# A change to a kernel

A Trainium2 kernel in raw Bass. Each change is traced through the code before it is run; then its result is given, and at the end why.

## The inputs

The reference program's inputs, by name, type and shape:

~~~text
L0_attn_x: float32 [4, 256, 256]
L0_attn_Wq: float32 [128, 256]
L0_attn_Wk: float32 [128, 256]
L0_attn_Wv: float32 [256, 256]
L0_attn_Wog: float32 [256, 256]
L0_attn_Wig: float32 [8, 256]
L0_attn_big: float32 [8]
L0_attn_Wfg: float32 [8, 256]
L0_attn_bfg: float32 [8]
L0_attn_gamma: float32 [8, 32]
L0_attn_Wout: float32 [256, 256]
L0_ffn_router_w: float32 [16, 256]
L0_ffn_expert_bias: float32 [16]
L0_ffn_gate_proj: float32 [16, 256, 224]
L0_ffn_up_proj: float32 [16, 256, 224]
L0_ffn_down_proj: float32 [16, 224, 256]
L1_attn_Wq: float32 [128, 256]
L1_attn_Wk: float32 [128, 256]
L1_attn_Wkg1: float32 [16, 256]
L1_attn_Wkg2: float32 [128, 16]
L1_attn_bkg2: float32 [128]
L1_attn_Wv: float32 [256, 256]
L1_attn_Wg: float32 [256, 256]
L1_attn_bg: float32 [256]
L1_attn_Wo: float32 [256, 256]
L1_ffn_gate_weight: float32 [32, 256]
L1_ffn_gate_up_proj: float32 [32, 192, 256]
L1_ffn_down_proj: float32 [32, 256, 96]
L1_ffn_layer_alpha: float32 []
~~~

## The kernel

This version passes the check below. Parts that the changes do not touch are left out, as marked.

~~~python
import itertools
from contextlib import ExitStack
import concourse.bass as bass
from concourse import mybir
ALU = mybir.AluOpType
ACT = mybir.ActivationFunctionType
F32 = mybir.dt.float32
F32R = mybir.dt.float32r
BF16 = mybir.dt.bfloat16
U32 = mybir.dt.uint32
I32 = mybir.dt.int32
AX_X = mybir.AxisListType.X
P = 128
BANK = 512
def build_kernel(nc, a, out):
    B, S, D = a["x"].shape
    T = B * S
    NT = T // P
    KD = D // P
    TB = S // P
    NH0 = 8
    DV0 = D // NH0
    DQ0 = P // NH0
    CAP = 15.0
    EPS_M = 1e-6
# ... lines 26 to 28 left out
    GATE_NORM = 16.0
    KSCALE = 128.0 ** -0.5
    EPS_G = 1e-5
    EPS_LN = 1e-5
    TAU = 0.05
    E0, I0 = a["gateup0"].shape[0], a["gateup0"].shape[2] // 2
    PAIR, QUAD = 2, 4
# ... lines 36 to 40 left out
    with ExitStack() as ctx:
        def sb(name, shape, dt=F32):
            return ctx.enter_context(nc.sbuf_tensor(name, shape, dt))
        def sem(name):
            return ctx.enter_context(nc.semaphore(name))
        PS = ctx.enter_context(nc.psum_tensor("PS", [P, 8, BANK], F32))
        def bank(n):
            return PS[:, n, :]
        TOP0 = 4
        SLOT_TILES = (T * TOP0 - E0) // P + E0
        TABLE = 48
        xg = nc.dram_tensor("xg", (SLOT_TILES * P, D), F32).ap()
        yg = nc.dram_tensor("yg", (SLOT_TILES * P, D), F32).ap()
        ident = sb("ident", [P, P])
        identb = sb("identb", [P, P], BF16)
        futb = sb("futb", [P, P], BF16)
# ... lines 57 to 76 left out
        chosen, onesb = zb[:, 0:NT * E0], zb[:, NT * E0:NT * E0 + P]
        tile_needs, tiles_to = [bg[:, c:c + n].bitcast(I32) for c, n in ((0, TABLE), (TABLE, E0))]
        XA = sb("XA", [P, NT, D])
        XB = sb("XB", [P, NT, D])
        XH = sb("XH", [P, KD, T], F32R)
        XL = sb("XL", [P, KD, T], F32R)
        HTH, HTL = XH, XL
        OGATE = sb("OGATE", [P, NT, D])
        HC = sb("HC", [P, NT, D])
        QT = sb("QT", [P, T])
        LT = QT[0:2 * (E0 + E1), :]
        VXC = NT * NH0 * (DV0 + 1)
        FA_WORDS = KD * T + KD * W0C + VXC + DV0 + 2 * T + KD * D + 2 * BANK
        SQ = sb("SQ", [P, 4, D])
        FA = sb("FA", [P, FA_WORDS])
        at = 0
        def take(n):
            nonlocal at
            at += n
            return FA[:, at - n:at]
        XT = take(KD * T).rearrange("p (k t) -> p k t", k=KD)
        W0T = take(KD * W0C).rearrange("p (k n) -> p k n", k=KD)
        VXF = take(VXC + DV0)
        VX = VXF[:, 0:VXC].rearrange("p (t h v) -> p t h v", t=NT, h=NH0)
        KTE = take(T)
        KTO = take(T)
        AOT = take(2 * BANK).rearrange("p (n c) -> p n c", n=2)
        WO0T = take(KD * D).rearrange("p (k n) -> p k n", k=KD)
        at = 0
        DEC = take(T)
        KT = take(T)
        STATE = take(2 * T).rearrange("p (s t) -> p s t", s=2)
        QS = take(2 * T).rearrange("p (s t) -> p s t", s=2)
        OT = take(KD * T).rearrange("p (k t) -> p k t", k=KD)
        GLA_WORDS = at
# ... lines 112 to 115 left out
        XG = FA[:, 2048:3072].rearrange("p (s d) -> p s d", s=4)
        YO = FA[:, 3072:4096].rearrange("p (s d) -> p s d", s=4)
        GT = FA[:, 4096:4096 + 20 * D].rearrange("p (s d) -> p s d", s=20)
        OSQ = [SQ[:].rearrange("p a d -> p (a d)"), QS[:, 0, :]]
        KG, KGL = OT[:, 0, :], OT[:, 1, :]
        MG = KD * 2 * I0
        MD = 2 * D
        SLOT = 2 * MG + 2 * MD
        EW3 = sb("EW3", [P, 2 * SLOT + max(2 * KD * W0C, 2 * KD * T)], F32R)
        RA = EW3[:, 2 * SLOT:]
# ... lines 126 to 128 left out
        VTH = RA[:, 0:KD * T].rearrange("p (k t) -> p k t", k=KD)
        VTL = RA[:, KD * T:2 * KD * T].rearrange("p (k t) -> p k t", k=KD)
# ... lines 131 to 138 left out
        WRT = sb("WRT", [P, KD, E0 + E1])
        WRC = E0 + E1
        WRS = sb("WRS", [P, KD, 2 * WRC], F32R)
        GI = sb("GI", [P, S])
        GF = sb("GF", [P, S])
        slots_f = GI[:, 0:NT * TOP0]
        etiles, elast, efirst = [GI[:, NT * TOP0 + n * E0:NT * TOP0 + (n + 1) * E0] for n in range(3)]
        NL = sb("NL", [P, S])
        AS = sb("AS", [P, S])
        MX = sb("MX", [P, S])
        rolled = NL[:, 0:P]
        NMH = sb("NMH", [P, S], F32R)
        NML = sb("NML", [P, S])
        NMD = sb("NMD", [P, 3 * P], F32R)
        BGH, BGL = NMH[0:1, 0:D], NMD[0:1, 0:D]
        ATF = sb("ATF", [P, 2, TB, P])
        EW = sb("EW", [P, 2, 3 * P])
        WW = sb("WW", [P, 3, 3 * P])
# ... lines 157 to 166 left out
        LG = sb("LG", [P, NT, E1])
        PR = sb("PR", [P, NT, E1])
        EQ = sb("EQ", [P, NT, E1])
# ... lines 170 to 178 left out
        CW = sb("CW", [P, NT, E1])
        EG = sb("EG", [P, 2, MG])
        ED = sb("ED", [P, 2, MD])
        round_mark = sb("round_mark", [P, 3])
        SIL = sb("SIL", [P, 2, 256])
        WEIGHTS = [WW[:, 0, :], WW[:, 1, :], WW[:, 2, :], SIL[:].rearrange("p a c -> p (a c)")[:, 0:3 * P]]
        MI = 3 * P
        HH = SQ[:].rearrange("p a d -> p (a d)")[:, 0:2 * MI].rearrange("p (s c) -> p s c", s=2)
        EHH = sb("EHH", [P, 2, MI], F32R)
        EHL = sb("EHL", [P, 2, MI], F32R)
# ... lines 189 to 307 left out
            def __init__(self, eng, s):
                self.eng, self.s, self.n = eng, s, 0
            def link(self, ins):
                ins.then_inc(self.s, 1)
                self.n += 1
                self.eng.wait_ge(self.s, self.n)
            def mark(self, ins):
                ins.then_inc(self.s, 1)
                self.n += 1
                return self.n
            def need(self, n):
                self.eng.wait_ge(self.s, n)
        def col(ap, n):
            return ap.unsqueeze(2).broadcast_to([P, ap.shape[1], n])
        def wait_past(eng, s, count):
            if not isinstance(count, int) or count > 0:
                eng.wait_ge(s, count)
        def wait_x(eng, n, t):
            eng.wait_ge(x_act if t // 2 % 2 else x_dve, n * (NT // 2) + 2 * (t // 4) + t % 2 + 1)
        class Moe:
            def __init__(self, n, E, I, pair, parts, chunks, top):
                self.n, self.E, self.I, self.pair, self.parts = n, E // (pair * parts), I * pair, pair, parts
                self.group = pair * parts
                self.top = top
                self.units = NT
                self.total = self.E * self.units
                self.body = 2 * self.units
                self.IC = chunks
                self.IP = self.I * parts // chunks
                self.gcols = KD * parts * 2 * self.I
                self.dcols = self.IC * D
            def part(self, u, j):
                return u * self.parts + (UP[self.n] - UB[self.n] * self.parts + j)
            def slot(self, e):
                w, c = W3[:, e % 3], self.IP
                return [EG[:, e % 2, :], w[:, 0:MG], w[:, MG:2 * MG], ED[0:c, e % 2, :], w[0:c, 2 * MG:2 * MG + MD],
                        w[0:c, 2 * MG + MD:SLOT]]
# ... lines 345 to 357 left out
        MOES = [Moe(0, E0, I0, 1, 1, 2, 4), Moe(1, E1, I1, PAIR, QUAD // PAIR, 3, 8)]
        UB = [0, 0, MOES[1].total]
        UP = [0, 0]
        EB = [0, MOES[0].E, MOES[0].E + MOES[1].E]
# ... lines 362 to 365 left out
            def step(pos, u, have_past):
                for j in range(max(m.parts, len(later))):
                    if j < m.parts:
                        now(pos, u, j)
                        if between is not None and not have_past and j == 0:
                            between(2 * pos)
                    if j < len(later):
                        fn, lag = later[j]
                        if have_past or pos >= lag:
                            fn((pos - lag) % m.body, u - lag)
                if between is not None and not have_past:
                    between(2 * pos + 1)
# ... lines 378 to 386 left out
        LN_BASE = (0, 1, 1 + NT // 2, 2 + NT // 2)
        SQUARES_AT = 12
        LATE_VALUES_AT = 1
        DISPATCH_AT = 7
        FLOOR_AT, EVAC_AT, TOKENS_AT = 2, 1, 4
        HEADS_AT, SQUARE_AT, SUMS_AT = (4, 5), (5, 6), (6, 7)
        HEAD_ORDER = (0, 3, 1, 2, 4, 7, 5, 6)
        block = ctx.enter_context(nc.Block())
        @block.sync
        def _(sp):
            sp.dma_start(XT, a["xT"].rearrange("(k p) t -> p k t", p=P)).then_inc(ld_xt, 16)
            sp.dma_start(W0T, a["w0T"].rearrange("(k p) n -> p k n", p=P)).then_inc(ld_w0, 16)
            consts = [(ident[:], a["ident"]), (identb[:], a["identb"]), (futb[:], a["futb"]),
                      (head_masks[:], a["head_masks"]), (gate_b[:], a["gate_b"]), (gamma[:], a["gamma"]),
                      (bias_r0[:], a["bias_r0"]), (alpha[:], a["alpha"]), (bkg[:], a["bkg"]), (bg[:], a["bg"]),
# ... lines 402 to 414 left out
            def load_expert(m, e, par, free_at):
                if free_at is not None:
                    sp.wait_ge(exp_split, free_at)
                gate_up, src = (a["gateup0"], a["down0"]) if m.n == 0 else (a["gateup1"], a["down1"])
                land_g, _, _, land_d, _, _ = m.buffers(par)
                sp.dma_start(land_g.rearrange("p (k c) -> p k c", k=KD),
                             gate_up[bass.ds(e, 1)].rearrange("o (k p) i -> p (o k) i", p=P)
                             ).then_inc(ld_exp[par], 16)
                sp.dma_start(land_d.rearrange("p (c d) -> p c d", d=D),
                             src[bass.ds(e, 1)].rearrange("o (c p) d -> p (o c) d", p=m.IP)
                             ).then_inc(ld_exp[par], 16)
            for m in MOES:
                load_expert(m, 0, 0, EB[1] if m.n else None)
                if m.n:
                    sp.wait_ge(s_done, DV1)
                load_expert(m, 1, 1, None)
                with sp.Fori(1, m.E // 2) as i:
                    for par in range(2):
                        load_expert(m, i * 2 + par, par, i * 2 + (EB[m.n] + par - 1))
            for t in range(NT):
                wait_x(sp, 3, t)
                sp.dma_start(outd[:, t, :], XA[:, t, :]).then_inc(stored, 16)
            sp.wait_ge(stored, 16 * NT)
        @block.gpsimd
        def _(pool):
            ch = Counter(pool, pool_chain)
            pool.dma_start(sel0[:], a["sel0"]).then_inc(ld_sel, 16)
            pool.dma_start(rep1[:], a["rep1"]).then_inc(ld_sel, 16)
            def split(hi, lo, src):
                ch.link(pool.tensor_scalar(hi, src, 1.0, 0.0, ALU.mult, ALU.add))
                return pool.tensor_tensor(lo, src, hi.bitcast(F32), ALU.subtract)
            pool.wait_ge(ld_w0, 16)
            pool.tensor_scalar(W0H[:, :, Q0:Q0 + 2 * P], W0T[:, :, Q0:Q0 + 2 * P], 1.0, 0.0, ALU.mult, ALU.add
                               ).then_inc(w0_hi, 1)
            pool.tensor_scalar(W0H[:, :, O0:O0 + D], W0T[:, :, O0:O0 + D], 1.0, 0.0, ALU.mult, ALU.add
                               ).then_inc(w0_hi, 1)
            ch.link(pool.memset(round_mark[:], 0.0))
            pool.wait_ge(ld_const, 16 * 15)
            pool.wait_ge(ld_wo0, 16)
            for k in range(KD):
                ch.link(pool.tensor_scalar(WO0T[:, k, :], WO0T[:, k, :], gamma[:, k:k + 1], 0.0, ALU.mult, ALU.add))
            split(WO0H[:], WO0L[:], WO0T).then_inc(w_split, 1)
            pool.wait_ge(ld_wr, 16)
            split(WRS[:, :, 0:WRC], WRS[:, :, WRC:2 * WRC], WRT[:]).then_inc(w_split, 1)
            pool.wait_ge(v_centred, 2)
            split(W1H[:], W1L[:], W1T).then_inc(w_split, 1)
            pool.wait_ge(ld_wo1, 16)
            split(WO1H[:], WO1L[:], WO1T).then_inc(w_split, 1)
            def split_expert(m, par, loaded, free_at, ordinal):
                pool.wait_ge(ld_exp[par % 2], loaded)
                if free_at is not None:
                    pool.wait_ge(dn_done, free_at)
                pool.tensor_tensor(round_mark[:, 0:1], round_mark[:, 1:2], round_mark[:, 2:3], ALU.add)
                g, gh, gl, d, dh, dl = m.buffers(par)
                pool.tensor_scalar(gh, g, 1.0, 0.0, ALU.mult, ALU.add).then_inc(pool_chain, 1)
                pool.tensor_scalar(dh, d, 1.0, 0.0, ALU.mult, ALU.add).then_inc(pool_chain, 1)
                pool.wait_ge(pool_chain, ordinal * 2 + (chained + 2))
                pool.tensor_tensor(gl, g, gh.bitcast(F32), ALU.subtract)
                pool.tensor_tensor(dl, d, dh.bitcast(F32), ALU.subtract
                                   ).then_inc(exp_split, 1)
            chained = ch.n
            loads = 16 * 2
            m = MOES[0]
            for e in range(3):
                if e == 2:
                    pool.wait_ge(vo_mm, NT)
                split_expert(m, e, loads * (e // 2 + 1), None, e)
            pool.tensor_tensor(round_mark[:, 0:1], round_mark[:, 1:2], round_mark[:, 2:3], ALU.add).then_inc(gu_split, 3)
            ch.n += 6
            for t in range(NT):
                pool.wait_ge(hc_ready, t + 1)
                pool.tensor_tensor(OGATE[:, t, :], OGATE[:, t, :], HC[:, t, :], ALU.mult).then_inc(og_ready, 1)
            split(BGH, BGL, bg[:]).then_inc(w_split, 1)
            chained = ch.n - 6
            pool.wait_ge(xg_zero, 16)
            pool.wait_ge(slots_ready, 1)
            for t in range(NT):
                wait_x(pool, 0, t)
                for k in range(TOP0):
                    n = t * TOP0 + k
                    pool.indirect_dma_start(
                        out=xg, out_offset=bass.IndirectOffsetOnAxis(ap=slots[:, n:n + 1], axis=0),
                        in_=XB[:, t, :], in_offset=None).then_inc(scattered, 16)
            pool.wait_ge(tables_ready, 1)
            for e in range(3, m.E):
                free_at = pool.value_load(tiles_to[0:1, e - 3:e - 2], min_val=1, max_val=SLOT_TILES)
                g, gh, gl, d, dh, dl = m.slot(e)
                pool.wait_ge(ld_exp[e % 2], loads * (e // 2 + 1))
                pool.wait_ge(sgu_done, free_at)
                pool.tensor_tensor(round_mark[:, 0:1], round_mark[:, 1:2], round_mark[:, 2:3], ALU.add)
                pool.tensor_scalar(gh, g, 1.0, 0.0, ALU.mult, ALU.add).then_inc(pool_chain, 1)
                pool.wait_ge(pool_chain, chained + 2 * e + 1)
                pool.tensor_tensor(gl, g, gh.bitcast(F32), ALU.subtract).then_inc(gu_split, 1)
                pool.wait_ge(tiles_done, free_at)
                pool.tensor_tensor(round_mark[:, 0:1], round_mark[:, 1:2], round_mark[:, 2:3], ALU.add)
                pool.tensor_scalar(dh, d, 1.0, 0.0, ALU.mult, ALU.add).then_inc(pool_chain, 1)
                pool.wait_ge(pool_chain, chained + 2 * e + 2)
                pool.tensor_tensor(dl, d, dh.bitcast(F32), ALU.subtract).then_inc(exp_split, 1)
            for r in range(4):
                pool.wait_ge(yg_st[r], 16 * len(range(r, SLOT_TILES, 4)))
            for t in range(NT):
                if t >= 5:
                    pool.wait_ge(back_used, t - 4)
                for k in range(TOP0):
                    n = t * TOP0 + k
                    pool.indirect_dma_start(
                        out=GT[:, n % 20, :], out_offset=None, in_=yg,
                        in_offset=bass.IndirectOffsetOnAxis(ap=slots[:, n:n + 1], axis=0)).then_inc(back_ld[t % 5], 16)
            m = MOES[1]
            had = loads * (EB[1] // 2)
            pool.wait_ge(tiles_done, SLOT_TILES)
            pool.wait_ge(q_ready, 4)
            g, gh, gl, d, dh, dl = m.buffers(0)
            done = chained + 2 * EB[1]
            for v in range(DV1):
                pool.wait_ge(s_done, v + 1)
                if v >= 2:
                    pool.wait_ge(qs_used, v - 1)
                c = slice(BANK if v == DV1 - 1 else 0, T)
                pool.tensor_tensor(QS[:, v % 2, c], STATE[:, v % 2, c], QT[:, c], ALU.mult).then_inc(qs_done, 1)
                if v == 1:
                    pool.wait_ge(ld_exp[0], had + loads)
                    pool.tensor_scalar(gh, g, 1.0, 0.0, ALU.mult, ALU.add).then_inc(pool_chain, 1)
                if v == 3:
                    pool.tensor_scalar(dh, d, 1.0, 0.0, ALU.mult, ALU.add).then_inc(pool_chain, 1)
                if v in (5, 7):
                    pool.wait_ge(pool_chain, done + 1)
                    c = slice((v - 5) // 2 * m.gcols // 2, (v - 3) // 2 * m.gcols // 2)
                    pool.tensor_tensor(gl[:, c], g[:, c], gh[:, c].bitcast(F32), ALU.subtract)
                if v == 9:
                    pool.wait_ge(pool_chain, done + 2)
                    pool.tensor_tensor(dl, d, dh.bitcast(F32), ALU.subtract).then_inc(exp_split, 1)
            pool.wait_ge(weights_ready, 2)
            split_expert(m, 1, had + loads, None, EB[1] + 1)
            with pool.Fori(1, m.E // 2) as i:
                for par in range(2):
                    split_expert(m, par, i * loads + (had + loads),
                                 i * m.body + (UB[1] + (par + 1) * m.units - m.body), i * 2 + (EB[1] + par))
        @block.scalar
        def _(act):
            ch = Counter(act, act_chain)
            warmed = itertools.count()
            def warm(func):
                c = next(warmed)
                act.activation(act_scratch[:, c:c + 1], ident[:, 0:1], func)
            act.wait_ge(ld_xt, 16)
            for k in range(KD):
# ... lines 562 to 567 left out
            ch.link(act.activation(GF[:], bank(1)[:, 0:S], ACT.Tanh, bias=gate_bs[:, 1:2], scale=1.0 / CAP))
            ch.link(act.activation(GF[:], GF[:], ACT.Exp, scale=-CAP))
            act.activation(GF[:], GF[:], ACT.Ln, bias=1.0).then_inc(soft_done, 1)
            act.wait_ge(qk_mm, 2)
# ... lines 572 to 578 left out
            act.wait_ge(nl_ready, 1)
            act.activation(NL[:], NL[:], ACT.Exp).then_inc(floor_ready, 1)
            act.wait_ge(at_ready, 1)
            def square(t):
                act.wait_ge(hc_ready, t + 1)
                if t >= 4:
                    act.wait_ge(sq_read, t - 3)
                act.activation(SQ[:, t % 4, :], HC[:, t, :], ACT.Square).then_inc(sq_done, 1)
            for u in range((B + 1) * NH0):
                b, h = u // NH0, u % NH0
                if b < B:
# ... lines 590 to 592 left out
                    c = 32 * b + HEAD_ORDER[h]
                    act.activation(EW[:, u % 2, 0:S], bank(u % 2)[:, 0:S], ACT.Exp, bias=ATF[:, 0, 0, c:c + 1])
                    act.activation(EW[:, u % 2, S:S + P], bank(u % 2)[:, S:S + P], ACT.Exp,
                                   bias=ATF[:, 0, 1, c:c + 1]).then_inc(e_ready, 1)
                if b >= 1 and h == EVAC_AT:
# ... lines 598 to 603 left out
            def head_rstd(n, nh):
                warm(ACT.Sqrt)
                act.wait_ge(var_ready, n + 1)
                act.activation(hr[:, :, 0:nh], hr[:, :, 0:nh], ACT.Sqrt).then_inc(rstd_ready, 1)
            def hi_parts(n, dst):
                for p in range(NT // 2):
                    act.wait_ge(tp_done, n * (NT // 2) + p + 1)
                    act.activation(dst[:, :, p * 2 * P:(p + 1) * 2 * P].rearrange("p k (t c) -> p t k c", t=2),
                                   bank(p).rearrange("p (t k c) -> p t k c", t=2, k=KD), ACT.Copy).then_inc(hi_done, 1)
            def layernorm(n, dst):
                warm(ACT.Sqrt)
                act.wait_ge(ln_var, LN_BASE[n] + 1)
                act.activation(rstd[:], rv[:], ACT.Sqrt).then_inc(ln_rstd, 1)
                act.wait_ge(ln_bias, LN_BASE[n] + 1)
                for t in range(NT):
                    if t // 2 % 2:
                        act.activation(dst[:, t, :], bank(4 + t // 2)[:, (t % 2) * D:(t % 2 + 1) * D], ACT.Identity,
                                       bias=nb[:, t:t + 1], scale=rstd[:, t:t + 1]).then_inc(x_act, 1)
                warm(ACT.Exp)
            def evacuate_logits(n):
                act.wait_ge(rt_mm, 3 * n + 1)
                act.activation(LT[:, 0:BANK], bank(0)[0:2 * WRC, :], ACT.Copy).then_inc(lt_read, 1)
            def router_exp(n, E):
                act.wait_ge(rt_max, n + 1)
                act.activation(PR[:, :, 0:E], LG[:, :, 0:E], ACT.Exp).then_inc(rt_exp, 1)
                warm(ACT.Silu)
            def moe_act(m):
                IP, I = m.IP, m.I
                def silu(pos, u, j):
                    s, q = (pos * m.parts + j) % 2, m.part(u, j)
                    act.wait_ge(gu_done, q + 1)
                    wait_past(act, h_ready, q - 1)
                    act.activation(SIL[:, s, 0:I], bank(s)[:, 0:I], ACT.Silu).then_inc(sil_done, 1)
                def hi(pos, u):
                    s = pos % 2
                    act.wait_ge(ht_done, u + 1)
                    wait_past(act, dn_done, u - 1)
                    act.activation(EHH[0:IP, s, 0:m.IC * P], bank(2 + s)[0:IP, 0:m.IC * P], ACT.Copy).then_inc(hhi_done, 1)
                run_units(act, m, silu, [(hi, 1)])
            def load_tile(i):
                act.dma_start(XG[:, i % 4, :], xg[i * P:(i + 1) * P, :]).then_inc(xg_ld[i % 4], 16)
            def store_tile(i):
                act.wait_ge(y_evac, i + 1)
                act.dma_start(yg[i * P:(i + 1) * P, :], YO[:, i % 4, :]).then_inc(yg_st[i % 4], 16)
            def sparse_act():
                I, IP, IC, N = MOES[0].I, MOES[0].IP, MOES[0].IC, SLOT_TILES
                def tokens_hi(i):
                    act.wait_ge(sx_tp, i + 1)
                    c = slice((i % 8) * P, (i % 8 + 1) * P)
                    act.activation(XH[:, :, c], bank(2 + i % 2)[:, 0:D].rearrange("p (k c) -> p k c", k=KD), ACT.Copy
                                   ).then_inc(sx_hi, 1)
                act.wait_ge(scattered, 16 * NT * TOP0)
                for i in range(3):
                    load_tile(i)
                tokens_hi(0)
                for i in range(N + 3):
                    if i + 1 < N:
                        tokens_hi(i + 1)
                    if i + 3 < N:
                        if i >= 1:
                            act.wait_ge(sx_tp, i)
                        load_tile(i + 3)
                    if i < N:
                        act.wait_ge(sgu_done, i + 1)
                        if i >= 2:
                            act.wait_ge(sh_ready, i - 1)
                        act.activation(SIL[:, i % 2, 0:I], bank(i % 2)[:, 0:I], ACT.Silu).then_inc(ssil_done, 1)
                    if 0 <= i - 1 < N:
                        v = i - 1
                        act.wait_ge(sht_done, v + 1)
                        if v >= 2:
                            act.wait_ge(tiles_done, v - 1)
                        act.activation(EHH[0:IP, v % 2, 0:IC * P], bank(4 + v % 2)[0:IP, 0:IC * P], ACT.Copy
                                       ).then_inc(shh_done, 1)
                    if 0 <= i - 3 < N:
                        store_tile(i - 3)
                    if 0 <= i - 2 < N:
                        v = i - 2
                        act.wait_ge(tiles_done, v + 1)
                        if v >= 4:
                            act.wait_ge(yg_st[v % 4], 16 * (v // 4))
                        act.activation(YO[:, v % 4, :], bank(6 + v % 2)[:, 0:D], ACT.Copy).then_inc(y_evac, 1)
            def layernorm_pairs(dst, hi):
                warm(ACT.Sqrt)
                for p in range(NT // 2):
                    two = slice(2 * p, 2 * p + 2)
                    act.wait_ge(ln_var, 1 + p + 1)
                    act.activation(rstd[:, two], rv[:, two], ACT.Sqrt).then_inc(ln_rstd, 1)
                    if p % 2:
                        act.wait_ge(ln_bias, 1 + p + 1)
                        for t in (2 * p, 2 * p + 1):
                            act.activation(dst[:, t, :], XB[:, t, :], ACT.Identity, bias=nb[:, t:t + 1],
                                           scale=rstd[:, t:t + 1]).then_inc(x_act, 1)
                    act.wait_ge(tp_done, 2 * (NT // 2) + p + 1)
                    act.activation(hi[:, :, p * 2 * P:(p + 1) * 2 * P].rearrange("p k (t c) -> p t k c", t=2),
                                   bank(p).rearrange("p (t k c) -> p t k c", t=2, k=KD), ACT.Copy).then_inc(hi_done, 1)
                warm(ACT.Exp)
            head_rstd(0, NH0)
            hi_parts(0, HTH)
            layernorm(0, XB)
            hi_parts(1, XH)
            evacuate_logits(0)
            router_exp(0, E0)
            sparse_act()
            layernorm_pairs(XA, XH)
            for hf in range(2):
                act.wait_ge(g_mm, hf + 1)
                act.activation(KGL[0:16, hf * BANK:(hf + 1) * BANK], bank(4 + hf)[0:16, :], ACT.Copy).then_inc(z_ready, 1)
            def value_hi(k, b0):
                for hf in range(2):
                    act.wait_ge(vt_mm, 2 * k + hf + 1)
                    act.activation(VTH[:, k, hf * BANK:(hf + 1) * BANK], bank(b0 + hf), ACT.Copy).then_inc(vt_hi, 1)
            value_hi(0, 0)
            halves = [slice(hf * BANK, (hf + 1) * BANK) for hf in range(2)]
            for hf in range(2):
                act.wait_ge(kg_abs, hf + 1)
                exps = ch.mark(act.activation(KGL[:, halves[hf]], KGL[:, halves[hf]], ACT.Exp, scale=-1.0))
            ch.need(exps)
            for hf in range(2):
                act.activation(KGL[:, halves[hf]], KGL[:, halves[hf]], ACT.Ln, bias=1.0).then_inc(kg_ln, 1)
            warm(ACT.Exp)
            for hf in range(2):
                act.wait_ge(g_mm, 5 + hf)
                act.activation(KT[:, hf * BANK:(hf + 1) * BANK], bank(2 + hf), ACT.Copy, scale=KSCALE).then_inc(k_ready, 1)
            for hf in range(2):
                act.wait_ge(kg_log_sigmoid, hf + 1)
                act.activation(DEC[:, halves[hf]], KG[:, halves[hf]], ACT.Exp, scale=1.0 / GATE_NORM
                               ).then_inc(dec_ready, 1)
            for hf in range(2):
                act.wait_ge(g_mm, 7 + hf)
                act.activation(QT[:, hf * BANK:(hf + 1) * BANK], bank(4 + hf), ACT.Copy).then_inc(q_ready, 1)
            value_hi(1, 6)
            for p in range(NT // 2):
                act.wait_ge(og_mm, p + 1)
                act.activation(OGATE[:, 2 * p:2 * p + 2, :], bank(6 + p % 2).rearrange("p (t d) -> p t d", t=2),
                               ACT.Silu).then_inc(og_silu, 1)
            for k, hf in ((0, 0), (0, 1), (1, 0)):
                act.wait_ge(qs_used, (k + 1) * DV1 // 2)
                c = slice(hf * BANK, (hf + 1) * BANK)
                act.activation(OT[:, k, c], bank(4 + 2 * k + hf), ACT.Copy).then_inc(ot_evac, 1)
                act.activation(OSQ[k][:, c], bank(4 + 2 * k + hf), ACT.Square).then_inc(osq_act, 1)
            head_rstd(1, NH1)
            hi_parts(3, HTH)
            layernorm(2, XB)
            hi_parts(4, XH)
            evacuate_logits(1)
            router_exp(1, E1)
            moe_act(MOES[1])
            layernorm(3, XA)
        @block.vector
        def _(dve):
            ch = Counter(dve, dve_chain)
            dve.memset(zb[:], 0.0).then_inc(zb_set, 1)
            dve.memset(EQ[:], 0.0).then_inc(zero_set, 1)
            for k in range(KD):
                dve.wait_ge(xt_hi, k + 1)
                dve.tensor_tensor(XL[:, k, :], XT[:, k, :], XH[:, k, :].bitcast(F32), ALU.subtract)
            def weights_lo(c0, cn):
                dve.tensor_tensor(W0L[:, :, c0:c0 + cn], W0T[:, :, c0:c0 + cn],
                                  W0H[:, :, c0:c0 + cn].bitcast(F32), ALU.subtract).then_inc(x0_split, 1)
            dve.wait_ge(w0_hi, 1)
            weights_lo(Q0, 2 * P)
            def centre_values(view, nh):
                acc = hn[:, 0:KD, 0:nh]
                for k in range(KD):
                    ins = dve.tensor_reduce(hn[:, k, 0:nh], view(k), AX_X, ALU.add)
                ch.link(ins)
                ch.link(dve.tensor_scalar(acc, acc, -1.0 / (D // nh), None, ALU.mult))
                for k in range(KD):
                    ins = dve.tensor_tensor(view(k), view(k), col(hn[:, k, 0:nh], D // nh), ALU.add)
                return ins
            centre_values(lambda k: W0T[:, k, V0:V0 + D].rearrange("p (h v) -> p h v", h=NH0), NH0).then_inc(v_centred, 1)
            dve.wait_ge(ld_const, 16 * 15)
            dve.tensor_scalar(gate_bs[:], gate_b[:], 1.0 / CAP, None, ALU.mult).then_inc(gate_bias, 1)
            dve.memset(VX[:, :, :, DV0:DV0 + 1], 1.0)
            dve.memset(VXF[:, VXC:VXC + DV0], 1.0).then_inc(ones_set, 1)
            dve.wait_ge(w0_hi, 2)
            weights_lo(O0, D)
            dve.wait_ge(w0v_hi, 1)
            weights_lo(V0, D)
            dve.wait_ge(qk_mm, 4)
            for hf in range(2):
                dve.tensor_scalar(KTE[:, hf * BANK:(hf + 1) * BANK], bank(4 + hf), head_masks[:, 0:1], None, ALU.mult)
                dve.tensor_scalar(KTO[:, hf * BANK:(hf + 1) * BANK], bank(4 + hf), head_masks[:, 1:2], None,
                                  ALU.mult).then_inc(k_ready, 1)
            dve.wait_ge(soft_done, 1)
            ch.link(dve.tensor_tensor_scan(NL[:], GF[:], GF[:], 0.0, ALU.add, ALU.max))
            dve.wait_ge(tanh_done, 1)
            ch.link(dve.scalar_tensor_tensor(out=AS[:], in0=GI[:], scalar=CAP, in1=NL[:], op0=ALU.mult, op1=ALU.add))
            ch.link(dve.tensor_tensor_scan(MX[:], AS[:], AS[:], 0.0, ALU.max, ALU.max))
# ... lines 794 to 820 left out
            def head_sums(t, nh):
                dve.wait_ge(sq_done, t + 1)
                dve.tensor_reduce(hs[:, t, 0:nh], SQ[:, t % 4, :].rearrange("p (h v) -> p h v", h=nh), AX_X, ALU.add
                                  ).then_inc(sq_read, 1)
            def head_var(n, nh, eps, src):
                ch.link(dve.tensor_scalar(hs[:, :, 0:nh], src, nh / D, eps, ALU.mult, ALU.add))
                dve.reciprocal(hr[:, :, 0:nh], hs[:, :, 0:nh]).then_inc(var_ready, 1)
            def dispatch_constants():
                ch.link(dve.scalar_tensor_tensor(out=earlier[:], in0=futb[:], scalar=0.0, in1=identb[:],
                                                 op0=ALU.is_equal, op1=ALU.subtract))
                ch.link(dve.tensor_copy(tile_no[:, 0:E1], iota_e[0:1, :]))
                ch.link(dve.tensor_scalar(tile_no[:, E1:TABLE], iota_e[0:1, 0:TABLE - E1], float(E1), None, ALU.add))
# ... lines 833 to 857 left out
            def apply_rstd(n, nh):
                dve.wait_ge(rstd_ready, n + 1)
                dve.wait_ge(og_ready, (n + 1) * NT)
                for t in range(NT):
                    dve.tensor_tensor(HC[:, t, :].rearrange("p (h v) -> p h v", h=nh),
                                      OGATE[:, t, :].rearrange("p (h v) -> p h v", h=nh),
                                      col(hr[:, t, 0:nh], D // nh), ALU.mult).then_inc(gated, 1)
            def lo_parts(n, dst, hi):
                for p in range(NT // 2):
                    dve.wait_ge(hi_done, n * (NT // 2) + p + 1)
                    ap = lambda x: x[:, :, p * 2 * P:(p + 1) * 2 * P].rearrange("p k (t c) -> p t k c", t=2)
                    for t in range(2):
                        ins = dve.tensor_tensor(ap(dst)[:, t], bank(p).rearrange("p (t k c) -> p t k c", t=2, k=KD)[:, t],
                                                ap(hi).bitcast(F32)[:, t], ALU.subtract)
                    ins.then_inc(lo_done, 1)
            def layernorm(n, dst, y, count):
                for p in range(NT // 2):
                    dve.wait_ge(y, count(p))
                    for t in (2 * p, 2 * p + 1):
                        stats = ch.mark(dve.bn_stats(st[:, t, :], bank(4 + p)[:, (t % 2) * D:(t % 2 + 1) * D]))
                ch.need(stats)
                for t in range(NT):
                    ins = dve.bn_aggr(mv[:, t, :], st[:, t, :])
                ch.link(ins)
                ch.link(dve.tensor_scalar(rv[:], mv[:, :, 1], EPS_LN, None, ALU.add))
                dve.reciprocal(rv[:], rv[:]).then_inc(ln_var, 1)
                dve.wait_ge(ln_rstd, LN_BASE[n] + 1)
                dve.scalar_tensor_tensor(out=nb[:], in0=mv[:, :, 0], scalar=-1.0, in1=rstd[:], op0=ALU.mult,
                                         op1=ALU.mult).then_inc(ln_bias, 1)
                for t in range(NT):
                    if t // 2 % 2 == 0:
                        dve.tensor_scalar(dst[:, t, :], bank(4 + t // 2)[:, (t % 2) * D:(t % 2 + 1) * D],
                                          mv[:, t, 0:1], rstd[:, t:t + 1], ALU.subtract, ALU.mult).then_inc(x_dve, 1)
# ... lines 891 to 916 left out
            def normalise(dst, src, k, floor):
                ch.link(dve.tensor_reduce(rsum[:], src[:, :, 0:k], AX_X, ALU.add))
                if floor is not None:
                    ch.link(dve.tensor_scalar(rsum[:], rsum[:], floor, None, ALU.max))
                ch.link(dve.reciprocal(rsum[:], rsum[:]))
                return dve.tensor_tensor(dst[:, :, 0:k], src[:, :, 0:k], col(rsum[:], k), ALU.mult)
# ... lines 923 to 958 left out
            def moe_dve(m):
                I, IP = m.I, m.IP
                W = I // m.pair
# ... lines 962 to 979 left out
                def lo(pos, u):
                    s = pos % 2
                    dve.wait_ge(hhi_done, u + 1)
                    c = slice(0, m.IC * P)
                    dve.tensor_tensor(EHL[0:IP, s, c], bank(2 + s)[0:IP, c], EHH[0:IP, s, c].bitcast(F32),
                                      ALU.subtract).then_inc(hlo_done, 1)
# ... lines 986 to 1017 left out
            def sparse_dve():
                I, IP, IC, N = MOES[0].I, MOES[0].IP, MOES[0].IC, SLOT_TILES
                def tokens_lo(i):
                    dve.wait_ge(sx_hi, i + 1)
                    c = slice((i % 8) * P, (i % 8 + 1) * P)
                    dve.tensor_tensor(XL[:, :, c], bank(2 + i % 2)[:, 0:D].rearrange("p (k c) -> p k c", k=KD),
                                      XH[:, :, c].bitcast(F32), ALU.subtract).then_inc(sx_lo, 1)
# ... lines 1025 to 1094 left out
            def value_lo(k, b0):
                for hf in range(2):
                    dve.wait_ge(vt_hi, 2 * k + hf + 1)
                    c = slice(hf * BANK, (hf + 1) * BANK)
                    dve.tensor_tensor(VTL[:, k, c], bank(b0 + hf), VTH[:, k, c].bitcast(F32), ALU.subtract
                                      ).then_inc(vt_lo, 1)
# ... lines 1101 to 1106 left out
            def kv_product(v):
                dve.wait_ge(vr_mm, v + 1)
                dve.tensor_tensor(spread_v(v), KT, spread_v(v), ALU.mult).then_inc(d1_done, 1)
# ... lines 1110 to 1124 left out
            for c in range(2):
                dve.tensor_copy(rolled[:, c * 64:(c + 1) * 64], ident[:, (1 - c) * 64:(2 - c) * 64])
            dve.wait_ge(s_done, DV1)
            dve.wait_ge(qs_used, DV1 - 2)
# ... lines 1129 to 1157 left out
        def _(pe):
            def mm3(o, lhs, rhs, start, stop):
                n = 3 * len(lhs)
                i = 0
                for (lh, ll), (rh, rl) in zip(lhs, rhs):
                    for l, r in ((lh, rh), (lh, rl), (ll, rh)):
                        ins = pe.matmul(o, l, r, start=start and i == 0, stop=stop and i == n - 1,
                                        skip_group_check=True)
                        i += 1
                return ins
            def xs(t):
                return [(XH[:, k, t * P:(t + 1) * P], XL[:, k, t * P:(t + 1) * P]) for k in range(KD)]
            def xm(hf):
                return [(XH[:, k, hf * BANK:(hf + 1) * BANK], XL[:, k, hf * BANK:(hf + 1) * BANK]) for k in range(KD)]
            def ws(wh, wl, c, n):
                return [(wh[:, k, c:c + n], wl[:, k, c:c + n]) for k in range(KD)]
            pe.wait_ge(zb_set, 1)
            def keep_warm(n, b):
                for _ in range(n):
                    pe.matmul(bank(b), zb[:, 0:P], zb[:], start=True, stop=True, skip_group_check=True)
# ... lines 1178 to 1195 left out
            def gates_to_tokens(src, dst):
                for tt in range(TB):
                    ins = pe.transpose(dst[:, tt * P:(tt + 1) * P], src[:, tt * P:(tt + 1) * P], ident[:])
                ins.then_inc(gt_mm, 1)
            pe.wait_ge(ld_const, 16 * 15)
# ... lines 1201 to 1203 left out
            def decays(u):
                r = bank(u % 2)
                if u >= 2:
                    pe.wait_ge(e_ready, u - 1)
                n = NH0 * (u // NH0) + HEAD_ORDER[u % NH0]
                sel = sel0[:, n:n + 1].broadcast_to([P, P])
                pe.matmul(r[:, 0:3 * P], sel, NMD[:], start=True, stop=False, skip_group_check=True)
                own = r.rearrange("p (n c) -> p n c", c=P)[:, 0:3:2, :]
                pe.matmul(own, identb[:], futb[:].unsqueeze(1).broadcast_to([P, 2, P]), start=False, stop=True,
                          skip_group_check=True).then_inc(r_ready, 1)
# ... lines 1214 to 1245 left out
            def heads_to_tokens(b):
                pe.wait_ge(ao_evac, 2 * (b + 1))
                pe.wait_ge(at_ready, 2)
                if b >= 1:
                    pe.wait_ge(hc_ready, b * TB)
                for tt in range(TB):
                    for p in range(NH0 // 2):
                        c = S * (p % 2) + tt * P
                        ins = pe.transpose(bank(6 + tt)[:, p * P:(p + 1) * P], AOT[:, p // 2, c:c + P], ident[:])
                    ins.then_inc(ao_tokens, 1)
            pe.wait_ge(ld_sel, 32)
# ... lines 1257 to 1272 left out
            def transposes(n, src, wait_tile):
                for p in range(NT // 2):
                    for t in range(2):
                        wait_tile(2 * p + t)
                    for t in range(2):
                        for k in range(KD):
                            ins = pe.transpose(bank(p)[:, (2 * t + k) * P:(2 * t + k + 1) * P],
                                               src[:, 2 * p + t, k * P:(k + 1) * P], ident[:])
                    ins.then_inc(tp_done, 1)
            def project(n, wh, wl):
                for t in range(NT):
                    if t % 2 == 0:
                        pe.wait_ge(lo_done, n * (NT // 2) + t // 2 + 1)
                    lhs = [(HTH[:, k, t * P:(t + 1) * P], HTL[:, k, t * P:(t + 1) * P]) for k in range(KD)]
                    mm3(bank(4 + t // 2)[:, (t % 2) * D:(t % 2 + 1) * D], lhs, ws(wh, wl, 0, D),
                        False, True).then_inc(y_done, 1)
# ... lines 1289 to 1301 left out
            def residual(src, tiles=range(NT)):
                for t in tiles:
                    pe.matmul(bank(4 + t // 2)[:, (t % 2) * D:(t % 2 + 1) * D], ident[:], src[:, t, :],
                              start=(t % 2 == 0), stop=True, skip_group_check=True)
            def moe_pe(m):
                I, IP, IC = m.I, m.IP, m.IC
# ... lines 1308 to 1310 left out
                def gate_up(pos, u, j):
                    s, par = (pos * m.parts + j) % 2, pos // m.units
                    if pos % m.units == 0 and j == 0:
                        first = (u - (base + pos)) // m.units if not isinstance(u, int) else 0
                        pe.wait_ge(exp_split, first + (EB[m.n] + par + 1))
                    wait_past(pe, h_ready, m.part(u, j) - 1)
                    wh, wl = [x.rearrange("p (k c) -> p k c", k=KD)[:, :, j * 2 * I:(j + 1) * 2 * I]
                              for x in m.buffers(par)[1:3]]
                    ins = mm3(bank(s)[:, 0:2 * I], xs(pos % m.units), ws(wh, wl, 0, 2 * I), True, True)
                    ins.then_inc(gu_done, 1)
                def turn(pos, u):
                    s = pos % 2
                    pe.wait_ge(h_ready, m.part(u, m.parts - 1) + 1)
                    wait_past(pe, hlo_done, u - 1)
                    for j in range(IC):
                        ins = pe.transpose(bank(2 + s)[0:IP, j * P:(j + 1) * P], HH[:, s, j * IP:(j + 1) * IP], ident[:])
                    ins.then_inc(ht_done, 1)
                def down(pos, u):
                    s, par = pos % 2, pos // m.units
                    pe.wait_ge(hlo_done, u + 1)
                    t = pos % m.units
                    lhs = [(EHH[0:IP, s, c * P:(c + 1) * P], EHL[0:IP, s, c * P:(c + 1) * P]) for c in range(IC)]
                    dh, dl = m.buffers(par)[4:6]
                    rhs = [(dh[:, c * D:(c + 1) * D], dl[:, c * D:(c + 1) * D]) for c in range(IC)]
                    ins = mm3(bank(4 + t // 2)[:, (t % 2) * D:(t % 2 + 1) * D], lhs, rhs, False, True)
                    ins.then_inc(dn_done, 1)
                run_units(pe, m, gate_up, [(turn, 1), (down, 2)])
                pe.wait_ge(dn_done, base + m.total)
            def ranks():
                pe.wait_ge(mask_ready, 1)
                pe.matmul(bank(3)[:, 0:NT * E0], earlier[:], chosen, start=True, stop=False, skip_group_check=True)
                for t in range(NT):
                    out = bank(3)[:, (t + 1) * E0:(NT + 1) * E0].rearrange("p (n e) -> p n e", e=E0)
                    ins = pe.matmul(out, onesb, chosen[:, t * E0:(t + 1) * E0].unsqueeze(1).broadcast_to([P, NT - t, E0]),
                                    start=False, stop=(t == NT - 1), skip_group_check=True)
                ins.then_inc(rank_mm, 1)
            def sparse_pe():
                m, N = MOES[0], SLOT_TILES
                I, IP, IC = m.I, m.IP, m.IC
                def take(i):
                    pe.wait_ge(xg_ld[i % 4], 16 * (i // 4 + 1))
                    if i >= 2:
                        pe.wait_ge(sx_lo, i - 1)
                    for k in range(KD):
                        ins = pe.transpose(bank(2 + i % 2)[:, k * P:(k + 1) * P], XG[:, i % 4, k * P:(k + 1) * P], ident[:])
                    ins.then_inc(sx_tp, 1)
                pars, needs = {}, {}
                def look_up(i):
                    needs[i] = pe.value_load(tile_needs[0:1, i:i + 1], min_val=1, max_val=m.E)
                    pars[i] = (needs[i] + 2) % 3
                def gate_up(i):
                    pe.wait_ge(gu_split, needs[i])
                    pe.wait_ge(sx_lo, i + 1)
                    if i >= 2:
                        pe.wait_ge(sh_ready, i - 1)
                    wh, wl = [W3[:, bass.ds(pars[i], 1), c:c + MG].rearrange("p o (k c) -> p (o k) c", k=KD)
                              for c in (0, MG)]
                    mm3(bank(i % 2)[:, 0:2 * I], xs(i % 8), ws(wh, wl, 0, 2 * I), True, True).then_inc(sgu_done, 1)
                def turn(i):
                    pe.wait_ge(sh_ready, i + 1)
                    if i >= 2:
                        pe.wait_ge(shl_done, i - 1)
                    for j in range(IC):
                        ins = pe.transpose(bank(4 + i % 2)[0:IP, j * P:(j + 1) * P], HH[:, i % 2, j * IP:(j + 1) * IP], ident[:])
                    ins.then_inc(sht_done, 1)
                def down(i):
                    pe.wait_ge(exp_split, needs[i])
                    pe.wait_ge(shl_done, i + 1)
                    if i >= 2:
                        pe.wait_ge(y_evac, i - 1)
                    lhs = [(EHH[0:IP, i % 2, c * P:(c + 1) * P], EHL[0:IP, i % 2, c * P:(c + 1) * P]) for c in range(IC)]
                    dh, dl = [W3[0:IP, bass.ds(pars[i], 1), c:c + MD].rearrange("p o (c d) -> p (o c) d", c=IC)
                              for c in (2 * MG, 2 * MG + MD)]
                    mm3(bank(6 + i % 2)[:, 0:D], lhs, [(dh[:, c, :], dl[:, c, :]) for c in range(IC)], True, True
                        ).then_inc(tiles_done, 1)
# ... lines 1386 to 1412 left out
            def feature_major(b0, c, done, after=None):
                for hf in range(2):
                    if after is not None:
                        pe.wait_ge(*after(hf))
                    mm3(bank(b0 + hf), ws(W1H, W1L, c, P), xm(hf), True, True).then_inc(done, 1)
# ... lines 1418 to 1427 left out
            def spread(v):
                s = v % 2
                if v >= 2:
                    pe.wait_ge(s_done, v - 1)
                for hf in range(2):
                    for i, part in enumerate((VTH, VTL)):
                        ins = pe.matmul(bank(2 * s + hf), rep1[:, v % 8, :], part[:, v // 8, hf * BANK:(hf + 1) * BANK],
                                        start=(i == 0), stop=(i == 1))
                ins.then_inc(vr_mm, 1)
            def gather_o(v):
                pe.wait_ge(qs_done, v + 1)
                if v == DV1 - 1:
                    pe.wait_ge(qs_last, 1)
                for hf in range(2):
                    q = (32 * ((v % 8) // 2) + 64 * hf) % P
                    ins = pe.matmul(bank(4 + 2 * (v // 8) + hf)[q:q + 32, :], block2[:, v % 2, :],
                                    QS[:, v % 2, hf * BANK:(hf + 1) * BANK], start=(v % 2 == 0), stop=(v % 2 == 1))
                ins.then_inc(qs_used, 1)
# ... lines 1446 to 1449 left out
            def late_values(hf):
                pe.wait_ge(g_read, hf + 1)
                mm3(bank(6 + hf), ws(W1H, W1L, V1 + P, P), xm(hf), True, True).then_inc(vt_mm, 1)
# ... lines 1453 to 1467 left out
            def sum_squares(k):
                pe.wait_ge(osq_act, 2 + k)
                for t in range(NT):
                    if k == 1 and t == NT // 2:
                        pe.wait_ge(osq_dve, 1)
                    ins = pe.matmul(bank(5)[:, t * NH1:(t + 1) * NH1], OSQ[k][:, t * P:(t + 1) * P], head_sum,
                                    start=(k == 0 and t == 0), stop=(k == 1), skip_group_check=True)
                if k == 1:
                    ins.then_inc(osq_sum, 1)
# ... lines 1477 to 1497 left out
            for p in range(NT // 2):
                for t in range(2):
                    for k in range(KD):
                        o, part = bank(p)[:, (2 * t + k) * P:(2 * t + k + 1) * P], OT[:, k, (2 * p + t) * P:(2 * p + t + 1) * P]
                        if p < NT // 4:
                            ins = pe.transpose(o, part, ident[:])
                        else:
                            ins = pe.matmul(o, part, rolled, start=True, stop=True, skip_group_check=True)
# ... lines 1506 to 1515 left out
def kernel(**inputs):
# ... lines 1517 to 1520 left out
    B, S, D = g["L0_attn_x"].shape
    P = 128
# ... lines 1523 to 1546 left out
    sums = np.concatenate([np.tile(np.eye(48, dtype=f32), (3, 1))[0:P],
                           np.tile(np.eye(NH1, dtype=f32), (P // NH1, 1))], 1)
    def rowsof(v):
        return np.ascontiguousarray(np.broadcast_to(v, (P,) + v.shape))
    wv1 = g["L1_attn_Wv"].reshape(NH1, DV1, D).transpose(1, 0, 2).reshape(D, D)
    arrays = {
        "x": g["L0_attn_x"],
        "xT": g["L0_attn_x"].reshape(B * S, D).T,
        "w0T": np.concatenate([g["L0_attn_Wv"], g["L0_attn_Wog"], g["L0_attn_Wq"], g["L0_attn_Wk"],
                               np.tile(g["L0_attn_Wig"], (4, 1)), np.tile(g["L0_attn_Wfg"], (4, 1))]).T,
        "wo0T": g["L0_attn_Wout"].T,
        "w1T": np.concatenate([wv1, g["L1_attn_Wg"], g["L1_attn_Wq"], g["L1_attn_Wk"],
                               np.tile(g["L1_attn_Wkg1"], (8, 1))]).T,
        "wo1T": g["L1_attn_Wo"].T,
        "wrT": np.concatenate([g["L0_ffn_router_w"], g["L1_ffn_gate_weight"]]).T,
        "gate_b": np.stack([np.tile(g["L0_attn_big"], P // NH0), np.tile(g["L0_attn_bfg"], P // NH0)], 1),
# ... lines 1563 to 1571 left out
        "down1": g["L1_ffn_down_proj"].transpose(0, 2, 1).reshape(8, 384, D),
        "ident": eye,
        "identb": eye.astype(bf),
        "futb": futb,
# ... lines 1576 to 1585 left out
    for name, v in arrays.items():
        v = np.ascontiguousarray(v)
        feeds[f"in_{name}"] = v
        aps[name] = nc.dram_tensor(f"in_{name}", v.shape, mybir.dt.from_np(v.dtype), kind="ExternalInput").ap()
    out = nc.dram_tensor("out_y", (B, S, D), F32, kind="ExternalOutput").ap()
# ... lines 1591 to 1594 left out
~~~

## The check

Each version is built for the chip and then run in the instruction-level simulator with its race detector on. The run must end, and the outputs must be finite and agree with the reference within bounds. A version can fail by a data race, a semaphore race, a deadlock, NaN or inf, wrong values, a read of memory that it has not written, or a refusal by the build. The simulator fills memory that was never written with NaN and refuses most reads of bytes that still belong to an earlier tile. The race detector takes semaphore waits and drains, with what follows from them, as order. Queue order serves between TensorE's matmuls and transposes, except in the row-tile case below; on another engine it does not order a compute instruction's write after an earlier compute instruction's read, whatever the distance. It also counts as data races, when nothing orders them, two engines on one PSUM bank and 32-partition quadrant, reads included; two matmuls from different row tiles of one tiling mode into one bank and quadrant; and two Pool instructions in which different Q7 cores both read or both write the same 16 partitions, the cores being counted from each operand's start partition. A wait on an engine's compute instruction covers its earlier compute instructions. Most reads of SBUF or PSUM bytes last written under another tensor's name are refused, padding included.

## Change 1, to the kernel above

~~~diff
--- before.py
+++ after.py
@@ -485,6 +485,10 @@
                 pool.wait_ge(hc_ready, t + 1)
                 pool.tensor_tensor(OGATE[:, t, :], OGATE[:, t, :], HC[:, t, :], ALU.mult).then_inc(og_ready, 1)
             split(BGH, BGL, bg[:]).then_inc(w_split, 1)
+            ch.link(pool.tensor_scalar(round_mark[:, 0:1].bitcast(I32), ident[:, 0:1].bitcast(I32), -0.5, 1597463007.0, ALU.mult, ALU.add))
+            ch.link(pool.tensor_tensor(round_mark[:, 1:2], round_mark[:, 0:1], round_mark[:, 0:1], ALU.mult))
+            ch.link(pool.scalar_tensor_tensor(out=round_mark[:, 1:2], in0=ident[:, 0:1], scalar=-0.5, in1=round_mark[:, 1:2], op0=ALU.mult, op1=ALU.mult))
+            ch.link(pool.memset(round_mark[:], 0.0))
             chained = ch.n - 6
             pool.wait_ge(xg_zero, 16)
             pool.wait_ge(slots_ready, 1)
~~~

### Trace

1. The single hunk adds four Pool instructions after `split(BGH, BGL, bg[:])` and before `chained = ch.n - 6`.
   - Line 1: `tensor_scalar` reads `ident[:, 0:1]` as I32 and writes `round_mark[:, 0:1]` as I32.
   - Line 2: `tensor_tensor` squares column 0 into column 1.
   - Line 3: `scalar_tensor_tensor` reads `ident[:, 0:1]` and column 1, and writes column 1.
   - Line 4: `memset` zeroes all three columns.
   - Each goes through `ch.link`, so `pool_chain` and `ch.n` rise by 4. No PSUM bank or DMA is touched.

2. Is `pool_chain` still counted correctly? The three early `split_expert` calls make 2 increments each, matched by `ch.n += 6`. Let n be the count after the BGH split's link. The new links reach n+1 to n+4, each waiting at its own value, and Pool is the only printed incrementer. The new `chained` is n+4-6 = n-2. At e=3 the first increment makes n+5, and the wait is `chained + 2 * e + 1` = n-2+7 = n+5. The second gives n+6 against n-2+8. These agree.

3. Do the later users move with it? At e=E0-1 the final wait is `chained + 2*E0`, exactly the total then. `done = chained + 2 * EB[1]` has the same value with EB[1]=E0, and the layer 1 expert 0 splits wait for `done + 1` and `done + 2`. `split_expert` reads `chained` through its closure: for ordinal EB[1]+1 it waits `2*EB[1] + 2 + chained + 2`, which is done+4 after two more increments. In the Fori, i=1, par=0 asks ordinal EB[1]+2, done+6, again the next pair. The first three calls ran while the older `chained` was bound. No wait is short or unreachable.

4. Can the new write to column 0 overlap the earlier ballast write, `round_mark[:, 0:1] ... .then_inc(gu_split, 3)`? That instruction has no wait of its own. Between it and the new line stands the link inside `split(BGH, BGL, bg[:])`, and a wait on a Pool instruction covers earlier ones, including the ballast's reads of columns 1 and 2. The hazard is closed by that link.

5. Are the four ordered among themselves? The Trainium skill's GPSIMD page warns that consecutive Pool instructions are no barrier between Q7 cores. Here each `link` waits before the next issues. All operands start at partition 0, so each core keeps its own 16 partitions. Line 3 overwrites its `in1` with the identical pattern, elementwise. The later ballast in the e=3 loop follows the memset's link.

6. Who writes `ident`? It is the first entry of `consts`, and Pool passed `pool.wait_ge(ld_const, 16 * 15)` before the gamma loop. No printed line writes it again. `round_mark` was zeroed by the early linked memset, and every column is written under its own name before it is read.

7. Does NaN or inf arise? Only partition 0 has 1.0 in column 0 of the identity. There, bits 1065353216 times -0.5 plus 1597463007 give about 1064786400, a float near 0.97. Elsewhere the input is 0 and the result is about 1597463040 after fp32 rounding, within int32; read as float that is about 1.32e19. Its square is about 1.74e38, below 3.4e38. Then 0 × -0.5 × 1.74e38 is a signed zero, not NaN. Partition 0 ends near -0.47. All values stay finite.

8. Do the results escape? The memset restores zeros before any ballast reads, and the ballast only adds 0 to 0. No output depends on it.

9. Is each instruction legal on Pool? All operands are SBUF and 4-byte aligned, so PSUM rules do not apply. Pool already uses `tensor_scalar`, `tensor_tensor` and `memset`. The int32 bitcast has the same element size, and a computed offset rounded to fp32 does no harm. `scalar_tensor_tensor` appears in printed code only on the Vector engine; the Trainium skill does not say whether GPSIMD accepts it. This stays an open build risk, with no stated rule against it.

10. Delay only: four small operations and their waits precede the scatter, and nothing they wait for depends on later Pool work. The left-out lines of `dispatch`, `router` and others are not needed for this.

11. No order, count or value fault was found. The riskiest new access is the column 0 write after the unmarked ballast, closed by the link in the BGH split. The forecast is a pass, with the Pool `scalar_tensor_tensor` being refused at build as the main alternative.

Verdict before the run: it passes the check (chance of passing: 57 in 100).

### Result

The version was refused by the build.

~~~text
ValueError: I-251: Engine Pool is invalid for TensorScalarPtr instruction. Must be DVE. A scalar_tensor_tensor runs only on the Vector engine (DVE), and the compiler refuses the program. Use nc.vector.scalar_tensor_tensor
  line 1595, in kernel: build_kernel(nc, aps, out)
  line 438, in build_kernel: @block.gpsimd
  line 490, in _: ch.link(pool.scalar_tensor_tensor(out=round_mark[:, 1:2], in0=ident[:, 0:1], scalar=-0.5, in1=round_mark[:, 1:2], op0=ALU.mult, op1=ALU.mult))
~~~

## Trying a fix

Step 9 names this as an open build risk: the build refuses I-251 at line 490, the `scalar_tensor_tensor` that the change puts on Pool, since a `scalar_tensor_tensor` runs only on DVE. A repair can form the same product from `tensor_tensor` and `tensor_scalar`, which Pool already uses, with a link after each.

~~~diff
--- before.py
+++ after.py
@@ -488,5 +488,6 @@
             ch.link(pool.tensor_scalar(round_mark[:, 0:1].bitcast(I32), ident[:, 0:1].bitcast(I32), -0.5, 1597463007.0, ALU.mult, ALU.add))
             ch.link(pool.tensor_tensor(round_mark[:, 1:2], round_mark[:, 0:1], round_mark[:, 0:1], ALU.mult))
-            ch.link(pool.scalar_tensor_tensor(out=round_mark[:, 1:2], in0=ident[:, 0:1], scalar=-0.5, in1=round_mark[:, 1:2], op0=ALU.mult, op1=ALU.mult))
+            ch.link(pool.tensor_tensor(round_mark[:, 1:2], ident[:, 0:1], round_mark[:, 1:2], ALU.mult))
+            ch.link(pool.tensor_scalar(round_mark[:, 1:2], round_mark[:, 1:2], -0.5, 0.0, ALU.mult, ALU.add))
             ch.link(pool.memset(round_mark[:], 0.0))
             chained = ch.n - 6
~~~

Both replacements are forms that Pool already issues, so the refusal of I-251 should go. The extra link raises `ch.n` by one before `chained = ch.n - 6`, and every later wait follows it. The product is zero or about -0.47, and the memset clears it. The remaining risk is the int32 `tensor_scalar` with float immediates, which a later build stage or the simulator may treat differently. That risk is small beside the direct cure. Chance of passing: 88 in 100.

The patched version passed the check.

The pass confirms that the build accepts `tensor_tensor` followed by `tensor_scalar` on Pool and that the wait counts still agree; the patched version was not run on a chip. It does not confirm the intermediate values, because the `memset` clears them before any later use. The patch cures the fault and keeps the whole computation, giving up only the fused form for one more instruction with the link that its read needs.

## Why change 1 failed

The refusal depends on the pairing of engine and instruction alone, and the rule comes from the build's message. No count, wait or value enters into it. Before the change, the printed compute instructions in the `@block.gpsimd` body were all `tensor_scalar`, `tensor_tensor` and `memset`, so the pairing did not arise there.

On a chip. The build refuses this version, so no program exists and nothing reaches a chip.

The trace in hindsight. Step 9 met the right place, then left it open with "no stated rule against it", and step 11 forecast a pass. That treated a missing prohibition as permission. Step 11 also calls the ballast "unmarked", but that instruction carries `.then_inc(gu_split, 3)`; what it lacks is a wait of its own on Pool, as step 4 says.

The printed code gave a hint, not a proof: the uses `out=AS[:]`, `out=earlier[:]` and `out=nb[:]` are all `dve.scalar_tensor_tensor`. A new engine and instruction pair deserved more weight than the semaphore counts that were safe.

The recount in steps 2 and 3 holds for the four links of the change. The patched version has five, and `chained = ch.n - 6` moves with them. Step 7's values are sound as arithmetic: 1597463007 - 532676608 = 1064786399, about 0.97 as a float, and 1.32e19 squared is about 1.74e38. The patched version ran instructions that form them, but the check compares only the outputs, so the pass does not confirm the bits.

To carry over. When a change puts an instruction on an engine where the printed kernel never issues it, check that engine and instruction pair before counting waits; `scalar_tensor_tensor` on Pool is refused by the build, and belongs on the Vector engine or has to be split into instructions that Pool accepts.
